# A change to a kernel

A Trainium2 kernel in raw Bass. Each change is traced through the code before it is run; then its result is given, and at the end why.

## The inputs

From the reference program:

~~~python
kernel_name = 'mk_early_fusion_embed_d1_tok_img768_r4_24fd2d'
~~~

The reference program's inputs, by name, type and shape:

~~~text
x: float32 [64, 3, 84, 84]
x_txt: int32 [64, 32]
L0_tok_w0: float32 [12, 3, 3, 3]
L0_tok_s0: float32 [12]
L0_tok_b0: float32 [12]
L0_tok_wdw: float32 [588, 1, 3, 3]
L0_tok_sdw: float32 [588]
L0_tok_bdw: float32 [588]
L0_tok_wpw: float32 [588, 12, 1, 1]
L0_tok_spw: float32 [588]
L0_tok_bpw: float32 [588]
L0_tok_w1: float32 [48, 12, 4, 4]
L0_tok_s1: float32 [48]
L0_tok_b1: float32 [48]
L0_tok_w2: float32 [48, 48, 2, 2]
L0_tok_s2: float32 [48]
L0_tok_b2: float32 [48]
L0_tok_w3: float32 [192, 48, 2, 2]
L0_tok_s3: float32 [192]
L0_tok_b3: float32 [192]
L0_txt_embedding: float32 [50257, 192]
L0_txt_pos_encoding: float32 [1, 512, 192]
L0_txt_ln_g: float32 [4, 192]
L0_txt_ln_b: float32 [4, 192]
L0_txt_in_w: float32 [4, 576, 192]
L0_txt_conv_w: float32 [4, 288, 1, 3]
L0_txt_dt_w: float32 [4, 288, 288]
L0_txt_dt_b: float32 [4, 288]
L0_txt_out_w: float32 [4, 192, 288]
L0_txt_layer_scale: float32 [4, 192]
L0_txt_final_g: float32 [192]
L0_txt_final_b: float32 [192]
L0_attn_W_qkv: float32 [192, 4608]
L0_attn_b_qkv: float32 [4608]
L0_attn_W_proj: float32 [1536, 192]
L0_attn_b_proj: float32 [192]
L0_ffn_Wr: float32 [8, 192]
L0_ffn_Wi: float32 [8, 768, 192]
L0_ffn_bi: float32 [8, 768]
L0_ffn_Wo: float32 [8, 192, 768]
L0_ffn_bo: float32 [8, 192]
~~~

## The kernel

This version passes the check below. Parts that the changes do not touch are left out, as marked.

~~~python
from contextlib import ExitStack
import concourse.bass as bass
from concourse import mybir
F32 = mybir.dt.float32
F32R = mybir.dt.float32r
BF16 = mybir.dt.bfloat16
I32 = mybir.dt.int32
U32 = mybir.dt.uint32
ALU = mybir.AluOpType
ACT = mybir.ActivationFunctionType
AX_X = mybir.AxisListType.X
BATCH = 64
D = 192
HALF = D // 2
TEXT_LEN = 32
IMG_LEN = 25
SEQ = IMG_LEN + TEXT_LEN
TOKENS = BATCH * SEQ
EPS = 1e-5
LN2 = 0.6931471805599453
LAYERS = 4
# ... lines 22 to 25 left out
def text_stage(nc, io, wait_carrier):
# ... lines 27 to 33 left out
    IN, C = 2 * DI_CHUNKS, DI_CHUNKS
    with ExitStack() as ctx:
        def sb(name, shape, dt=F32):
            return ctx.enter_context(nc.sbuf_tensor("txt_sb_" + name, shape, dt))
        def ps(name, shape):
            return ctx.enter_context(nc.psum_tensor("txt_ps_" + name, shape, F32))
        def sem(name):
            return ctx.enter_context(nc.semaphore("txt_" + name))
# ... lines 42 to 48 left out
        taps = sb("taps", [HALF, LAYERS, C, 3])
# ... lines 50 to 74 left out
        const_loaded = sem("const_loaded")
# ... lines 76 to 103 left out
        scaled = sem("scaled")
        final_ready = sem("final_ready")
        h_stored = sem("h_stored")
# ... lines 107 to 402 left out
HEADS = 8
TILES = TOKENS // PAIR
SCALING = float(D) ** 0.5
def attention_stage(nc, io, rows, wait_carrier):
    GB = 4
    GT = GB * SEQ
# ... lines 409 to 411 left out
    BLOCKS = 2 * HEADS // 2 * 3
# ... lines 413 to 415 left out
    STAGES = 3
    PART = 4
# ... lines 418 to 421 left out
    BIG, SMALL = 128, D - 128
    PIECES_AT = ((0,), (1, 2), (3,), (4, 5))
    with ExitStack() as ctx:
        def sb(name, shape, dt=F32):
            return ctx.enter_context(nc.sbuf_tensor("att_sb_" + name, shape, dt))
        def ps(name, shape):
            return ctx.enter_context(nc.psum_tensor("att_ps_" + name, shape, F32))
        def sem(name):
            return ctx.enter_context(nc.semaphore("att_" + name))
# ... lines 431 to 469 left out
        const_loaded = sem("const_loaded")
# ... lines 471 to 645 left out
        def _(pe):
# ... lines 647 to 689 left out
            def turn_probs(b, j):
# ... lines 691 to 696 left out
                last.then_inc(probs_turned, 1)
            def mix_values(b, j):
# ... lines 699 to 706 left out
                mm.then_inc(out_done, 1)
            def project_out(pair, pair_par):
# ... lines 709 to 715 left out
                mm.then_inc(proj_done, 1)
# ... lines 717 to 746 left out
            pe.wait_ge(const_loaded, 16 * 4)
# ... lines 748 to 762 left out
        def _(act):
# ... lines 764 to 767 left out
            def take_blocks(group, par, blocks):
                for blk in blocks:
# ... lines 770 to 777 left out
                    if third < 2:
                        act.activation(wide[:, 2 * cp + third, :], slot, ACT.Identity,
                                       bias=qk_b[:, blk:blk + 1]).then_inc(ring_read, 1)
                    else:
                        act.activation(narrow[:, 2 * cp, :], slot[0:SMALL, :], ACT.Identity,
                                       bias=qk_b[0:SMALL, blk:blk + 1])
                        act.activation(narrow[:, 2 * cp + 1, :], slot[SMALL:128, :], ACT.Identity,
                                       bias=qk_b[SMALL:128, blk:blk + 1]).then_inc(ring_read, 1)
            def take_mixed(b, pair, j):
# ... lines 787 to 793 left out
                for odd in range(2):
                    last = act.activation(outT_rest[odd * SMALL:(odd + 1) * SMALL, pair_par, :, tokens],
                                          mixed[0:SMALL, 1, odd:HEADS:2, :], ACT.Copy)
                last.then_inc(outT_ready, 1)
# ... lines 798 to 813 left out
            act.wait_ge(const_loaded, 16 * 4)
# ... lines 815 to 823 left out
        def _(dve):
# ... lines 825 to 854 left out
            def add_residual(pair, par, t):
                dve.wait_ge(proj_done, pair + 1)
                dve.tensor_tensor(h1[:, par, t, :], h1[:, par, t, :], proj_ps[:, 0:D], ALU.add).then_inc(h1_ready, 1)
# ... lines 858 to 866 left out
            def out_normalise(tile, par, t):
                dve.wait_ge(out_rstd_ready, tile + 1)
                dve.sem_inc(wait_carrier, 1)
                dve.tensor_scalar(rows[:, bass.ds(tile, 1), 0:D].rearrange("p t d -> p (t d)"), h1[:, par, t, :],
                                  out_mv[:, 0:1], out_rstd[:, 0:1], ALU.subtract, ALU.mult).then_inc(out_normed, 1)
# ... lines 872 to 886 left out
            def body(group, par, k):
                for j in range(GB):
# ... lines 889 to 914 left out
                    dve.tensor_reduce(row_sum[:], p, AX_X, ALU.add).then_inc(sum_step, 1)
                    dve.wait_ge(sum_step, b * 3 + 1)
                    dve.tensor_scalar(sum_scaled[:], row_sum[:], SCALING, None, ALU.mult).then_inc(sum_step, 1)
# ... lines 918 to 920 left out
                    dve.tensor_tensor(p, p, wide(inv_sum), ALU.mult).then_inc(probs_ready, 1)
# ... lines 922 to 929 left out
            dve.wait_ge(const_loaded, 16 * 4)
# ... lines 931 to 942 left out
            take_turned_probs(BATCH - 1)
            dve.wait_ge(h_biased, groups)
            add_residual(TILES - 1, 1, 1)
            out_statistics(TILES - 1, 1, 1)
            out_normalise(TILES - 1, 1, 1)
IMG = 84
GRID = 7
REG = IMG // GRID
C0, C1, C2 = 3, 12, 48
SETS = 10
PER_SET = 5
UNITS = 4
UI = 8
IN_ROWS = PER_SET * C0 * 3
# ... lines 957 to 962 stand in the diff
    Y0 = 2 + (REG + 2) * ROW_Y0
    RPX = REG * REG
    PIX = UI * RPX
    TAPS, SPOTS = 16, 9
    OUT = IMG // 4
    KEPT = OUT - 1
    BI = 2 * UI
# ... lines 970 to 999 stand in the diff
        def ps(name, shape):
            return ctx.enter_context(nc.psum_tensor("img_ps_" + name, shape, F32))
        def sem(name):
            return ctx.enter_context(nc.semaphore("img_" + name))
        eye = sb("eye", [128, 64])
        w0 = sb("w0", [128, 3, 64])
# ... lines 1006 to 1015 stand in the diff
        y0 = sb("y0", [128, 2, UNITS, Y0])
        y0_swapped = sb("y0_swapped", [128, Y0])
        diag = sb("diag", [128, 2, 9, 64])
        acc = sb("acc", [128, ACCS, PIX])
        y1 = sb("y1", [128, 2, PIX])
        y1_pe = sb("y1_pe", [128, 2, PIX // 2])
# ... lines 1022 to 1040 stand in the diff
        dw_tap = sem("dw_tap")
        dw_done = sem("dw_done")
        y1_ready = sem("y1_ready")
        pw_done = sem("pw_done")
# ... lines 1045 to 1055 stand in the diff
        def full_half(h):
            return slice(64 * h, 64 * h + 64)
        def shifted(tile, ky, kx):
            at = ky * ROW_Y0 + kx
            return tile[:, at:at + REG * ROW_Y0].rearrange("p (y g c) -> p y g c", g=UI, c=PITCH)
        def images(lanes, s, i, first, ky, kx):
            return shifted(y0[lanes, s % 2, i], ky, kx)[:, :, first:first + 2, 0:REG]
        def window(s, i, ky, kx):
            return shifted(y0[:, s % 2, i], ky, kx).rearrange("p y g c -> p (y g) c")[:, :, 0:REG]
        def by_tap(lanes, j, bank):
            return y2[lanes, 2 * j + bank].rearrange("p (d n) -> p d n", d=4)[:, :, 0:2 * REG * 3].rearrange(
# ... lines 1067 to 1074 stand in the diff
            def load_x(n):
                if n >= UNITS * SETS:
                    return
                s, i = divmod(n, UNITS)
                if n >= 2:
                    before = divmod(n - 2, UNITS)
                    sp.wait_ge(ring_filled, ring_at["conv0", before[0], before[1], 1] + 1)
# ... lines 1082 to 1088 stand in the diff
                sp.wait_ge(taps_stored[b], 32 * (s + 1))
                if s >= 1:
                    sp.wait_ge(ring_filled, ring_at["conv1", s - 1, b] + 1)
                src = io["img_taps"][b].rearrange("h (r k c) (t n) -> k c t (h r) n", k=2, c=C1 // 2, t=TAPS)
                for k in range(2):
                    sp.dma_start(cols[:, b, k], src[k].rearrange("c t r n -> (c t) r n")).then_inc(cols_loaded[b], 16)
# ... lines 1095 to 1111 stand in the diff
                at = UNITS * (s + 1) + 2
                load_x(at)
                load_x(at + 1)
                if s >= 1:
                    store_taps(s - 1, 0)
                load_x(at + 2)
                if s >= 1:
                    load_cols(s - 1, 0)
                if s < SETS:
                    swap(s)
                if s >= 1:
                    store_taps(s - 1, 1)
# ... lines 1124 to 1145 stand in the diff
                k = ring_at[use]
                if k >= 2:
                    pe.wait_ge(ring_emptied, k - 1)
                return ring[:, k % 2]
            def conv0(s, i):
                n = UNITS * s + i
                pe.wait_ge(x_loaded[n % 2], 32 * (n // 2 + 1))
                for j in range(2):
                    out = enter("conv0", s, i, j)
                    for dx in range(3):
                        for h, c in QUADS:
                            at = (4 * j + 2 * c) * XI
                            rows = x[64 * h:64 * h + IN_ROWS, n % 2, at:at + 2 * XI].rearrange("p (r c) -> p r c", c=REG + 2)
                            mm = pe.matmul(out[full_half(c), h, 0:2 * RPX], w0[64 * h:64 * h + IN_ROWS, dx, :],
                                           rows[:, :, dx:dx + REG], start=(dx == 0), stop=(dx == 2))
# ... lines 1161 to 1167 stand in the diff
                    for c, h in QUADS:
                        mm = pe.matmul(out[full_half(h), c, 0:2 * RPX], diag[half(c), s % 2, t, :],
# ... lines 1170 to 1180 stand in the diff
                else:
                    pe.wait_ge(y1_ready, PE_UNIT * s + i + 1)
                for j in range(2):
                    for c, h in QUADS:
                        w = pw_w[half(c), 0, s, :]
                        at = 4 * j + 2 * h
                        if i == PE_UNIT:
                            src = y1_pe[half(c), j, 2 * h * RPX:(2 * h + 2) * RPX].rearrange("p (y g c) -> p y g c", g=2, c=REG)
                        else:
                            src = y1[half(c), (PE_UNIT * s + i) % 2].rearrange("p (y g c) -> p y g c", g=UI, c=REG)[:, :, at:at + 2]
                        pe.matmul(by_tap(full_half(h), j, c), w, split_x(src), start=True, stop=False)
                    for c, h in QUADS:
                        if i == PE_UNIT and c != h:
                            src = shifted(y0_swapped[half(c)], 1, 1)[:, :, 4 * j + 2 * c:4 * j + 2 * c + 2, 0:REG]
                        elif i == PE_UNIT:
                            src = images(half(c), s, i, 4 * j + 2 * c, 1, 1)
                        else:
                            src = images(half(c), s, i, 4 * j + 2 * h, 1, 1)
                        mm = pe.matmul(by_tap(full_half(h), j, c), eye[half(c), :], split_x(src), start=False, stop=True)
                mm.then_inc(pw_done, 1)
            def conv1(s, b):
                pe.wait_ge(cols_loaded[b], 32 * (s + 1))
                out = enter("conv1", s, b)
                for bank in range(2):
                    for k in range(2):
                        for side in range(2):
                            spots = cols[:, b, k, side * PER_SET:(side + 1) * PER_SET, bank * UI * SPOTS:(bank + 1) * UI * SPOTS]
# ... lines 1208 to 1255 stand in the diff
                for j in range(2):
# ... lines 1257 to 1263 stand in the diff
            def gelu_depthwise(s, i):
                m = PE_UNIT * s + i
# ... lines 1266 to 1285 stand in the diff
                    src = y2[:].rearrange("p b (d n) -> p b d n", d=4)[:, :, :, 0:2 * REG * 3].rearrange(
                        "p b d (g v w e) -> p w b d g v e", v=3, w=4, e=3)[:, dy]
                    last = act.activation(dst, src, ACT.Gelu, bias=par[:, s, P_BPW:P_BPW + 1])
                last.then_inc(taps_ready, 1)
            def take_conv1(s, b):
                k = ring_at["conv1", s, b]
                act.wait_ge(ring_filled, k + 1)
                for bank in range(2):
                    src = ring[:, k % 2, bank, 0:PER_SET * UI * SPOTS].rearrange("p (f y x) -> p f y x", y=3, x=3 * PER_SET)
                    at = b * BI + bank * UI
                    for ry in range(GRID):
                        r0, r1 = max(PER_SET * s, GRID * ry), min(PER_SET * (s + 1), GRID * (ry + 1))
                        if r0 >= r1:
                            continue
                        ny, x0 = min(3, KEPT - 3 * ry), 3 * (r0 - GRID * ry)
                        nx, from_x = min(3 * (r1 - r0), KEPT - x0), 3 * (r0 - PER_SET * s)
                        dst = z1[:, at:at + UI].rearrange("p f (y x) -> p f y x", x=KEPT)[:, :, 3 * ry:3 * ry + ny, x0:x0 + nx]
# ... lines 1303 to 1346 stand in the diff
                        m = PE_UNIT * s + i
                        out = acc[:, m % ACCS, :].rearrange("p (n c) -> p n c", c=REG)
                        w = par[:, s, P_DW + 3 * ky + kx:P_DW + 3 * ky + kx + 1]
                        src = window(s, i, ky, kx)
                        if k == 0:
                            dve.wait_ge(ring_emptied, ring_at["conv0", s, i, 1] + 1)
                            if m >= ACCS:
                                dve.wait_ge(y1_ready, m - ACCS + 1)
                            done = dve.tensor_scalar(out, src, w, None, ALU.mult)
                        else:
# ... lines 1357 to 1370 stand in the diff
ROW = D + 2
SLOT = 128
SLOTS = (2 * TOKENS + EXPERTS * (SLOT - 1)) // SLOT
REGION = TOKENS + SLOT
SPARE = EXPERTS * REGION
def routing_stage(nc, io, best, slots):
    BT = ROUTE_TILES
    NB = TILES // BT
    BE = BT * EXPERTS
    with ExitStack() as ctx:
        def sb(name, shape, dt=F32):
            return ctx.enter_context(nc.sbuf_tensor("rt_sb_" + name, shape, dt))
        def ps(name, shape):
            return ctx.enter_context(nc.psum_tensor("rt_ps_" + name, shape, F32))
        def sem(name):
            return ctx.enter_context(nc.semaphore("rt_" + name))
# ... lines 1387 to 1394 left out
        zeros = sb("zeros", [128, D])
        pad_rows = sb("pad_rows", [128, ROW])
        second = sb("second", [PAIR, TILES, ROW])
        rows = (best, second)
        xnT = sb("xnT", [HALF, 2, 2, PAIR])
        logits = sb("logits", [PAIR, TILES, EXPERTS])
        top = sb("top", [PAIR, TILES, 8])
# ... lines 1402 to 1408 left out
        before = sb("before", [PAIR, TILES + 1, EXPERTS])
# ... lines 1410 to 1431 left out
        const_loaded = sem("const_loaded")
# ... lines 1433 to 1456 left out
        def _(sp):
            for dst, name in ((ident, "ident"), (router_w, "router_w"), (earlier, "earlier"), (token_no, "token_no"),
                              (pad_no, "pad_no"), (region_at, "region_at"), (slot_no, "slot_no")):
                sp.dma_start(dst[:], io[name]).then_inc(const_loaded, 16)
            sp.wait_ge(consts_set, 3)
            sp.dma_start(io["out"][TOKENS:TOKENS + SLOT], zeros[:]).then_inc(zeros_stored, 16)
# ... lines 1463 to 1465 left out
            for e in range(EXPERTS):
                at = sp.value_load(pad_at[0:1, e:e + 1], min_val=e * REGION, max_val=e * REGION + TOKENS)
                sp.dma_start(io["dispatch"][bass.ds(at, SLOT), :], pad_rows[:]).then_inc(pads_stored, 16)
# ... lines 1469 to 1471 left out
        def _(pool):
            pool.iota(number[:], pattern=[[1, EXPERTS]], base=0, channel_multiplier=0,
                      allow_small_or_imprecise_dtypes=True).then_inc(consts_set, 1)
            pool.memset(zeros[:], 0.0).then_inc(consts_set, 1)
            pool.memset(pad_rows[:], 0.0).then_inc(consts_set, 1)
            pool.wait_ge(consts_set, 3)
            def dispatch(b):
# ... lines 1479 to 1482 left out
                for t in range(b * BT, (b + 1) * BT):
                    for k in range(2):
                        pool.indirect_dma_start(io["dispatch"], bass.IndirectOffsetOnAxis(dest[:, k, t:t + 1], 0),
                                                rows[k][:, t, :], None).then_inc(scattered, 16)
# ... lines 1487 to 1490 left out
        def _(pe):
            pe.wait_ge(const_loaded, 16 * 7)
            def turn(t):
                if t >= 2:
                    pe.wait_ge(xnT_ready, t - 1)
                for h in range(2):
                    last = pe.transpose(turned_ps[:, t % 2, h * PAIR:(h + 1) * PAIR],
                                        best[:, t, h * HALF:(h + 1) * HALF], ident[0:PAIR, 0:PAIR])
                last.then_inc(turned, 1)
            def logits_of(t):
# ... lines 1501 to 1504 left out
                for h in range(2):
                    mm = pe.matmul(logits_ps[:, b % 2, i * EXPERTS:(i + 1) * EXPERTS], xnT[:, t % 2, h, :],
                                   router_w[:, h, :], start=(h == 0), stop=(h == 1))
                mm.then_inc(logits_done, 1)
            def count(b):
                at = slice(b * BT, (b + 1) * BT)
# ... lines 1511 to 1529 left out
        def _(act):
            def ratio_of(b):
                at = slice(b * BT, (b + 1) * BT)
                act.wait_ge(gap_ready, b + 1)
                act.activation(ratio[:, at], gap[:, at], ACT.Exp).then_inc(ratio_ready, 1)
# ... lines 1535 to 1544 left out
        def _(dve):
# ... lines 1546 to 1551 left out
            def route(b):
# ... lines 1553 to 1561 left out
                dve.tensor_tensor(gap[:, at], top[:, at, 1], top[:, at, 0], ALU.subtract).then_inc(gap_ready, 1)
# ... lines 1563 to 1570 left out
                dve.tensor_tensor(either[:, at], picked[:, 0], picked[:, 1], ALU.add).then_inc(either_ready, 1)
# ... lines 1572 to 1582 left out
                dve.tensor_tensor(place[:], place_ps[:, b % 2, 0:BE].rearrange("p (t e) -> p t e", e=EXPERTS),
                                  region_at[:], ALU.add).then_inc(place_read, 1)
# ... lines 1585 to 1591 left out
                dve.tensor_copy(dest[:, :, at], dest_f[:]).then_inc(dest_ready, 1)
            dve.memset(before[:, 0, :], 0.0).then_inc(before_ready, 1)
            dve.wait_ge(before_ready, 1)
            dve.wait_ge(consts_set, 3)
            dve.wait_ge(const_loaded, 16 * 7)
# ... lines 1597 to 1628 left out
def expert_stage(nc, io, slots, wait_carrier):
# ... lines 1630 to 1633 left out
    HB = FB // 2
    with ExitStack() as ctx:
        def sb(name, shape, dt=F32):
            return ctx.enter_context(nc.sbuf_tensor("moe_sb_" + name, shape, dt))
        def ps(name, shape):
            return ctx.enter_context(nc.psum_tensor("moe_ps_" + name, shape, F32))
        def sem(name):
            return ctx.enter_context(nc.semaphore("moe_" + name))
# ... lines 1642 to 1724 left out
        def _(pool):
            def add(s, i, k):
# ... lines 1727 to 1731 left out
                pool.indirect_dma_start(io["out"], bass.IndirectOffsetOnAxis(x[:, i, D:D + 1].bitcast(U32), 0),
                                        result[:, i % 2, :], None, compute_op=ALU.add).then_inc(added, 16)
# ... lines 1734 to 1736 left out
        def _(pe):
            def turn(s, i, k):
# ... lines 1739 to 1741 left out
                for h in range(2):
                    last = pe.transpose(turned_ps[:, i % 2, h * SLOT:(h + 1) * SLOT],
                                        x[:, i, h * HALF:(h + 1) * HALF], ident[:])
                last.then_inc(turned, 1)
            def up(s, i, k):
                pe.wait_ge(up_loaded[i % 2], use_of_pair(i, k) * 32)
                pe.wait_ge(xT_ready, s + 1)
                for b in range(2):
                    if reached(s, 2):
                        pe.wait_ge(hidden_ready, (s - 2) * FB + (b + 1) * HB)
                    for m in range(b * HB, (b + 1) * HB):
                        for h in range(2):
                            mm = pe.matmul(up_ps[:, (i % 2) * 2 + b, (m - b * HB) * SLOT:(m - b * HB + 1) * SLOT],
                                           up_w[:, i % 2, h, m * 128:(m + 1) * 128], xT[:, i % 2, h, :],
                                           start=(h == 0), stop=(h == 1))
                    mm.then_inc(up_done, 1)
            def down_of(s, i, k):
# ... lines 1759 to 1762 left out
                for m in range(FB):
                    mm = pe.matmul(down_ps[:, i % 2, 0:D], hidden[:, i % 2, m, :],
                                   down[:, i % 2, m * D:(m + 1) * D], start=(m == 0), stop=(m == FB - 1))
                mm.then_inc(down_done, 1)
# ... lines 1767 to 1787 left out
        def _(act):
            def gelu(s, i, k):
# ... lines 1790 to 1792 left out
                for m in range(FB):
                    if m % HB == 0:
                        act.wait_ge(up_done, s * 2 + (m // HB + 1))
                    act.activation(hidden[:, i % 2, m, :],
                                   up_ps[:, (i % 2) * 2 + m // HB, (m % HB) * SLOT:(m % HB + 1) * SLOT], ACT.Gelu,
                                   bias=up_b[:, i % 2, m:m + 1]).then_inc(hidden_ready, 1)
            over_slots(act, gelu)
        @block.vector
        def _(dve):
# ... lines 1802 to 1807 left out
            def weigh(s, i, k):
# ... lines 1809 to 1812 left out
                dve.tensor_tensor(biased[:, i % 2], down_ps[:, i % 2, 0:D], down[:, i % 2, FB * D:(FB + 1) * D],
                                  ALU.add).then_inc(bias_added, 1)
# ... lines 1815 to 1838 left out
def build_program(nc, io):
    with nc.semaphore("wait_carrier") as wait_carrier:
        image_stage(nc, io, wait_carrier)
        text_stage(nc, io, wait_carrier)
        with nc.sbuf_tensor("slots", [1, 3, SLOTS], I32) as slots:
            with nc.sbuf_tensor("rows", [PAIR, TILES, ROW], F32) as rows:
                attention_stage(nc, io, rows, wait_carrier)
                routing_stage(nc, io, rows, slots)
            expert_stage(nc, io, slots, wait_carrier)
def _layouts(a):
# ... lines 1849 to 1876 left out
    pw = a["L0_attn_W_proj"].reshape(HEADS, D, D)
# ... lines 1878 to 1886 left out
        for dy in range(3):
# ... lines 1888 to 1896 left out
    out["img_x"] = img_x.reshape(SETS * UNITS, 2, IN_ROWS, UI * XI)
    w0 = np.zeros((2, 64, 3, 64), f)
    for r in range(PER_SET):
        w0[:, r * 9:(r + 1) * 9, :, r * C1:(r + 1) * C1] = a["L0_tok_w0"].transpose(1, 2, 3, 0).reshape(9, 3, C1)
    out["img_w0"] = w0.reshape(128, 3, 64)
    def on_lanes(v):
        return np.tile(np.pad(v, ((0, 64 - LANES), (0, 0))), (2, 1))
    out["img_sb0"] = on_lanes(np.tile(np.stack([a["L0_tok_s0"], a["L0_tok_b0"]], 1), (PER_SET, 1)))
    def by_region(v):
        return np.pad(v.reshape(GRID * GRID, C1, -1), ((0, 1), (0, 0), (0, 0))).reshape(SETS, LANES, -1)
    par = np.concatenate([by_region(a["L0_tok_wdw"]), by_region(a["L0_tok_sdw"]), by_region(a["L0_tok_bdw"]), by_region(a["L0_tok_bpw"])], 2)
    out["img_par"] = on_lanes(par.transpose(1, 0, 2).reshape(LANES, -1)).reshape(128, SETS, -1)
    wpw = by_region(a["L0_tok_wpw"]).reshape(SETS, PER_SET, C1, C1)
    spw = by_region(a["L0_tok_spw"]).reshape(SETS, PER_SET, C1)
    pw = np.zeros((2, 2, 64, SETS, 64), f)
    for r in range(PER_SET):
        own = slice(r * C1, (r + 1) * C1)
# ... lines 1914 to 1933 stand in the diff
    down_b = np.broadcast_to(a["L0_ffn_bo"][:, None, :], (EXPERTS, P, D))
    out["up_b"] = a["L0_ffn_bi"].reshape(EXPERTS, F // P, P).transpose(0, 2, 1)
    out["down_w"] = np.concatenate([down_w, down_b], 2)
    out["earlier"] = np.stack([np.triu(np.ones((PAIR, PAIR)), 1), np.ones((PAIR, PAIR))], 1).astype(np.float32)
    out["token_no"] = np.arange(TOKENS, dtype=np.int32).reshape(TILES, PAIR).T
    out["pad_no"] = (TOKENS + np.arange(SLOT, dtype=np.int32))[:, None]
    starts = np.arange(EXPERTS, dtype=np.float32) * REGION
    out["region_at"] = np.broadcast_to(starts, (PAIR, ROUTE_TILES, EXPERTS))
    out["slot_no"] = np.arange(SLOTS, dtype=np.float32)[None]
    return {name: np.ascontiguousarray(v) for name, v in out.items()}
def kernel(**inputs):
# ... lines 1945 to 1949 left out
    io = {name: nc.dram_tensor("in_" + name, v.shape, mybir.dt.from_np(v.dtype), kind="ExternalInput").ap()
          for name, v in arrays.items()}
    io["out"] = nc.dram_tensor("out_dram", (TOKENS + SLOT, D), F32, kind="ExternalOutput").ap()
    io["h"] = nc.dram_tensor("h_dram", (TOKENS, D), F32).ap()
    io["v"] = nc.dram_tensor("v_dram", (TOKENS, HEADS * D), F32).ap()
    io["img_taps"] = nc.dram_tensor("img_taps_dram", (2, 2, LANES, 16 * 2 * UI * 9), F32).ap()
    io["dispatch"] = nc.dram_tensor("dispatch_dram", (SPARE + SLOT, ROW), F32).ap()
# ... lines 1957 to 1959 left out
~~~

## The check

Each version is built for the chip and then run in the instruction-level simulator with its race detector on. The run must end, and the outputs must be finite and agree with the reference within bounds. A version can fail by a data race, a semaphore race, a deadlock, NaN or inf, wrong values, a read of memory that it has not written, or a refusal by the build. The simulator fills memory that was never written with NaN and refuses most reads of bytes that still belong to an earlier tile.

## Change 1, to the kernel above

~~~diff
--- before.py
+++ after.py
@@ -957,6 +957,7 @@
 LANES = PER_SET * C1
 XI = REG * (REG + 2)
 PE_UNIT = UNITS - 1
+ONES_ROW = (1.0, 16.0)
 def image_stage(nc, io, wait_carrier):
     PITCH = REG + 1
     ROW_Y0 = UI * PITCH
@@ -970,30 +971,47 @@
     RUN = BI * SPOTS
     P_DW, P_SDW, P_BDW, P_BPW, P_LEN = 0, 9, 10, 11, 12
     ORDER = [(1, 1)] + [(i // 3, i % 3) for i in range(9) if i != 4]
-    ACCS = 4
+    ACCS = 5
+    OUT_X = 5
     QUADS = [(0, 0), (0, 1), (1, 0), (1, 1)]
-    ring_at = {}
+    LAST = SETS - 1
+    LATE = 3
+    STRIP = OUT_X * BATCH // 4
+    CONV2_AFTER = {4: 0, 6: 1, 7: 2}
+    ring_at, pw_at = {}, {}
     def enter_ring(*use):
         ring_at[use] = len(ring_at)
+    def enter_pw(s, i):
+        pw_at[s, i] = len(pw_at)
     for i in range(UNITS):
         for j in range(2):
             enter_ring("conv0", 0, i, j)
-    for s in range(SETS + 1):
+    for s in range(SETS):
         if s >= 1:
             enter_ring("dw", s - 1, 0)
         if s >= 2:
-            enter_ring("conv1", s - 2, 1)
+            enter_ring("conv1", s - 2, 0)
+        if s - 1 in CONV2_AFTER:
+            enter_ring("conv3", CONV2_AFTER[s - 1])
         for i in range(UNITS):
             if s >= 1 and i == 2:
                 enter_ring("dw", s - 1, 1)
+                if s >= 2:
+                    enter_ring("conv1", s - 2, 1)
+            if s >= 1:
+                enter_pw(s - 1, i)
             if s + 1 < SETS:
                 for j in range(2):
                     enter_ring("conv0", s + 1, i, j)
-        if s >= 1:
-            enter_ring("conv1", s - 1, 0)
-    enter_ring("conv1", SETS - 1, 1)
-    def pw_at(s, i):
-        return UNITS * s + i
+        if s in CONV2_AFTER:
+            enter_ring("conv2", CONV2_AFTER[s])
+    for j in range(2):
+        enter_ring("dw", LAST, j)
+    for i in (PE_UNIT, 0, 1, 2):
+        enter_pw(LAST, i)
+    for use in (("conv1", LAST - 1, 0), ("conv1", LAST - 1, 1), ("conv2", LATE), ("conv1", LAST, 0), ("conv3", LATE),
+                ("conv1", LAST, 1), ("conv2", LATE + 1), ("conv3", LATE + 1)):
+        enter_ring(*use)
     with ExitStack() as ctx:
         def sb(name, shape, dt=F32):
             return ctx.enter_context(nc.sbuf_tensor("img_sb_" + name, shape, dt))
@@ -1006,10 +1024,10 @@
         sb0 = sb("sb0", [128, 2])
         w1 = sb("w1", [96, 2, 64])
         sb1 = sb("sb1", [128, 2])
-        w2 = sb("w2", [128, 4, 128])
+        w2 = sb("w2", [128, 4, 64])
         sb2 = sb("sb2", [128, 2])
         w3 = sb("w3", [128, 4, D])
-        sb3 = sb("sb3", [128, 2, D])
+        scale3 = sb("scale3", [128, D])
         par = sb("par", [128, SETS, P_LEN])
         pw_w = sb("pw_w", [128, 2, SETS, 64])
         x = sb("x", [128, 2, UI * XI])
@@ -1022,19 +1040,18 @@
         taps = sb("taps", [128, 2, TAPS, RUN])
         cols = sb("cols", [96, 2, 2, 2 * PER_SET, RUN])
         z1 = sb("z1", [128, BATCH // 2, KEPT * KEPT])
+        z2 = sb("z2", [128, 2, 4, 2 * STRIP])
+        tok = sb("tok", [STRIP, 2, 2, 2, D])
         ring = ps("ring", [128, 2, 2, 512])
         y2 = ps("y2", [128, 4, 512])
-        tok = y0[0:4 * IMG_LEN].rearrange("p a u n -> p (a u n)")[:, 0:16 * D].rearrange("p (n d) -> p n d", d=D)
-        scaled = acc[0:4 * IMG_LEN].rearrange("p a n -> p (a n)")[:, 0:4 * D].rearrange("p (n d) -> p n d", d=D)
-        z2 = taps[:].rearrange("p b t n -> p (b t n)")[:, 0:4 * 32 * IMG_LEN].rearrange("p (t n) -> p t n", t=4)
         x_loaded = [sem(f"x_loaded_{b}") for b in range(2)]
         conv0_weights_loaded = sem("conv0_weights_loaded")
         par_loaded = sem("par_loaded")
         const_loaded = sem("const_loaded")
         even_pads_set = sem("even_pads_set")
         odd_pads_set = sem("odd_pads_set")
-        pw_scaled = sem("pw_scaled")
-        diag_ready = sem("diag_ready")
+        weights_scaled = sem("weights_scaled")
+        diag_loaded = [sem("diag_loaded_even"), sem("diag_loaded_odd")]
         ring_filled = sem("ring_filled")
         ring_emptied = sem("ring_emptied")
         y0_swap_done = sem("y0_swap_done")
@@ -1045,11 +1062,6 @@
         taps_ready = sem("taps_ready")
         taps_stored = [sem("taps_stored_0"), sem("taps_stored_1")]
         cols_loaded = [sem("cols_loaded_0"), sem("cols_loaded_1")]
-        conv2_done = sem("conv2_done")
-        z2_ready = sem("z2_ready")
-        conv3_done = sem("conv3_done")
-        tok_scaled = sem("tok_scaled")
-        tok_ready = sem("tok_ready")
         h_stored = sem("h_stored")
         def half(h):
             return slice(64 * h, 64 * h + LANES)
@@ -1067,8 +1079,6 @@
                 "p d (g y e) -> p g y e d", g=2, e=3)
         def split_x(view):
             return view.rearrange("p y g (e d) -> p g y e d", d=4)
-        def last_ps(n):
-            return y2[0:4 * IMG_LEN, n % 4, 0:D]
         block = ctx.enter_context(nc.Block())
         @block.sync
         def _(sp):
@@ -1082,7 +1092,7 @@
                 for h in range(2):
                     sp.dma_start(x[64 * h:64 * h + IN_ROWS, n % 2], io["img_x"][n, h]).then_inc(x_loaded[n % 2], 16)
             def store_taps(s, b):
-                sp.wait_ge(taps_ready, pw_at(s, 2 * b + 1) + 1)
+                sp.wait_ge(taps_ready, max(pw_at[s, 2 * b], pw_at[s, 2 * b + 1]) + 1)
                 for h in range(2):
                     sp.dma_start(io["img_taps"][b, h], taps[half(h), b].rearrange("p t n -> p (t n)")).then_inc(taps_stored[b], 16)
             def load_cols(s, b):
@@ -1095,17 +1105,30 @@
             def swap(s):
                 sp.wait_ge(ring_emptied, ring_at["conv0", s, PE_UNIT, 1] + 1)
                 if s >= 1:
-                    sp.wait_ge(pw_done, pw_at(s - 1, PE_UNIT) + 1)
+                    sp.wait_ge(pw_done, pw_at[s - 1, PE_UNIT] + 1)
                 for h in range(2):
                     sp.dma_start(y0_swapped[half(h)], y0[half(1 - h), s % 2, PE_UNIT]).then_inc(y0_swap_done, 16)
+            def load_diag(s):
+                if s >= 2:
+                    sp.wait_ge(ring_filled, ring_at["dw", s - 2, 1] + 1)
+                sp.dma_start(diag[:, s % 2], io["img_diag"][s]).then_inc(diag_loaded[s % 2], 16)
+            def store_tokens(k):
+                sp.wait_ge(ring_emptied, ring_at["conv3", k] + 1)
+                rows = io["h"].rearrange("(a c f t) d -> a c f t d", a=2, c=2, t=SEQ)
+                for c in range(2):
+                    for a in range(2):
+                        sp.dma_start(rows[a, c, :, k * OUT_X:(k + 1) * OUT_X], tok[:, k % 2, c, a].rearrange("(f t) d -> f t d", t=OUT_X)
+                                     ).then_inc(h_stored, 16)
             load_x(0)
             for dst, name in ((w0, "img_w0"), (sb0, "img_sb0")):
                 sp.dma_start(dst[:], io[name]).then_inc(conv0_weights_loaded, 16)
             load_x(1)
-            for dst, name in ((par, "img_par"), (pw_w, "img_pw"), (eye, "img_eye")):
+            for dst, name in ((par, "img_par"), (pw_w, "img_pw"), (w3, "img_w3"), (scale3, "img_scale3")):
                 sp.dma_start(dst[:], io[name]).then_inc(par_loaded, 16)
-            for dst, name in ((w1, "img_w1"), (sb1, "img_sb1"), (w2, "img_w2"), (sb2, "img_sb2"), (w3, "img_w3"), (sb3, "img_sb3")):
+            for dst, name in ((eye, "img_eye"), (w1, "img_w1"), (sb1, "img_sb1"), (w2, "img_w2"), (sb2, "img_sb2")):
                 sp.dma_start(dst[:], io[name]).then_inc(const_loaded, 16)
+            load_diag(0)
+            load_diag(1)
             for n in range(2, 2 + UNITS):
                 load_x(n)
             for s in range(SETS + 1):
@@ -1124,22 +1147,19 @@
                 load_x(at + 3)
                 if s >= 1:
                     load_cols(s - 1, 1)
-            rows = io["h"].rearrange("(a q g t) d -> q g t a d", a=2, g=4, t=SEQ)
-            for q in range(8):
-                sp.wait_ge(tok_ready, 2 * q + 2)
-                for g in range(4):
-                    sp.dma_start(rows[q, g, 0:IMG_LEN], tok[g * IMG_LEN:(g + 1) * IMG_LEN, 2 * q:2 * q + 2, :]).then_inc(h_stored, 16)
-            sp.wait_ge(h_stored, 16 * 32)
+                if 2 <= s + 1 < SETS:
+                    load_diag(s + 1)
+                if s - 1 in CONV2_AFTER:
+                    store_tokens(CONV2_AFTER[s - 1])
+            store_tokens(LATE)
+            store_tokens(LATE + 1)
+            sp.wait_ge(h_stored, 16 * 4 * OUT_X)
         @block.gpsimd
         def _(pool):
             pool.memset(y0[:, 1].rearrange("p u n -> p (u n)"), 0.0).then_inc(odd_pads_set, 1)
-            pool.wait_ge(par_loaded, 48)
-            pool.tensor_tensor(pw_w[:, 0], pw_w[:, 0], pw_w[:, 1], ALU.mult).then_inc(pw_scaled, 1)
-            for s in range(SETS):
-                if s >= 2:
-                    pool.wait_ge(ring_filled, ring_at["dw", s - 2, 1] + 1)
-                pool.tensor_tensor(diag[:, s % 2], eye[:].unsqueeze(1).to_broadcast([128, 9, 64]),
-                                   par[:, s, P_DW:P_DW + 9].unsqueeze(2).to_broadcast([128, 9, 64]), ALU.mult).then_inc(diag_ready, 1)
+            pool.wait_ge(par_loaded, 64)
+            pool.tensor_tensor(pw_w[:, 0], pw_w[:, 0], pw_w[:, 1], ALU.mult).then_inc(weights_scaled, 1)
+            pool.tensor_tensor(w3[:], w3[:], scale3[:].unsqueeze(1).to_broadcast([128, 4, D]), ALU.mult).then_inc(weights_scaled, 1)
         @block.tensor
         def _(pe):
             def enter(*use):
@@ -1161,7 +1181,7 @@
                     mm.then_inc(ring_filled, 1)
             def depthwise(s, j):
                 if j == 0:
-                    pe.wait_ge(diag_ready, s + 1)
+                    pe.wait_ge(diag_loaded[s % 2], 16 * (s // 2 + 1))
                     pe.wait_ge(ring_emptied, ring_at["conv0", s, PE_UNIT, 1] + 1)
                 out = enter("dw", s, j)
                 for t in range(9):
@@ -1170,11 +1190,11 @@
                                        images(half(c), s, PE_UNIT, 4 * j + 2 * h, t // 3, t % 3), start=(t == 0), stop=(t == 8))
                 mm.then_inc(ring_filled, 1)
             def pointwise(s, i):
-                m = pw_at(s, i)
+                m = pw_at[s, i]
                 if m >= 1:
                     pe.wait_ge(taps_ready, m)
                 if m == 0:
-                    pe.wait_ge(pw_scaled, 1)
+                    pe.wait_ge(weights_scaled, 2)
                 if i == PE_UNIT:
                     pe.wait_ge(ring_emptied, ring_at["dw", s, 1] + 1)
                     pe.wait_ge(y0_swap_done, 32 * (s + 1))
@@ -1208,48 +1228,60 @@
                             mm = pe.matmul(out[full_half(side), bank, 0:PER_SET * UI * SPOTS].rearrange("p (n r e) -> p r n e", r=PER_SET, e=3),
                                            w1[:, k, :], spots.rearrange("p r (n e) -> p r n e", e=3), start=(k == 0), stop=(k == 1))
                 mm.then_inc(ring_filled, 1)
+            def conv2(k):
+                out = enter("conv2", k)
+                z = z1[:].rearrange("p f (y x) -> p y f x", x=KEPT)
+                for t in range(4):
+                    for a, c in QUADS:
+                        y = 4 * k + t // 2
+                        mm = pe.matmul(out[full_half(c), a, 0:4 * STRIP], w2[full_half(a), t, :],
+                                       z[full_half(a), y:y + 3:2, 16 * c:16 * c + 16, t % 2:t % 2 + 19:2], start=(t == 0), stop=(t == 3))
+                mm.then_inc(ring_filled, 1)
+            def conv3(k):
+                pe.wait_ge(ring_emptied, ring_at["conv2", k] + 1)
+                out = enter("conv3", k)
+                for a in range(2):
+                    for t in range(4):
+                        for c in range(2):
+                            mm = pe.matmul(out[0:STRIP, c, a * D:(a + 1) * D], z2[full_half(c), k % 2, t, a * STRIP:(a + 1) * STRIP],
+                                           w3[full_half(c), t, :], start=(t == 0), stop=(t == 3))
+                mm.then_inc(ring_filled, 1)
             pe.wait_ge(conv0_weights_loaded, 32)
             for i in range(UNITS):
                 conv0(0, i)
-            pe.wait_ge(const_loaded, 16 * 6)
-            for s in range(SETS + 1):
+            pe.wait_ge(const_loaded, 16 * 5)
+            for s in range(SETS):
                 if s >= 1:
                     depthwise(s - 1, 0)
                 if s >= 2:
-                    conv1(s - 2, 1)
+                    conv1(s - 2, 0)
+                if s - 1 in CONV2_AFTER:
+                    conv3(CONV2_AFTER[s - 1])
                 for i in range(UNITS):
+                    if s >= 1 and i == 2:
+                        depthwise(s - 1, 1)
+                        if s >= 2:
+                            conv1(s - 2, 1)
                     if s >= 1:
-                        if i == 2:
-                            depthwise(s - 1, 1)
                         pointwise(s - 1, i)
                     if s + 1 < SETS:
                         conv0(s + 1, i)
-                if s >= 1:
-                    conv1(s - 1, 0)
-            conv1(SETS - 1, 1)
-            z = z1[:].rearrange("p b (y x) -> p b y x", x=KEPT)
-            for i in range(8):
-                if i == 0:
-                    pe.wait_ge(ring_emptied, len(ring_at))
-                if i >= 4:
-                    pe.wait_ge(z2_ready, i - 3)
-                for t in range(4):
-                    mm = pe.matmul(ring[:, i // 2 % 2, i % 2, 0:400], w2[:, t, :],
-                                   z[:, 4 * i:4 * i + 4, t // 2:t // 2 + 19:2, t % 2:t % 2 + 19:2],
-                                   start=(t == 0), stop=(t == 3))
-                mm.then_inc(conv2_done, 1)
-            for n in range(16):
-                q, a = divmod(n, 2)
-                pe.wait_ge(z2_ready, q + 1)
-                if n == 0:
-                    pe.wait_ge(taps_ready, UNITS * SETS)
-                if n >= 4:
-                    pe.wait_ge(tok_scaled, n - 3)
-                at = q * 4 * IMG_LEN
-                for t in range(4):
-                    mm = pe.matmul(last_ps(n), z2[64 * a:64 * a + 64, t, at:at + 4 * IMG_LEN],
-                                   w3[64 * a:64 * a + 64, t, :], start=(t == 0), stop=(t == 3))
-                mm.then_inc(conv3_done, 1)
+                if s in CONV2_AFTER:
+                    conv2(CONV2_AFTER[s])
+            depthwise(LAST, 0)
+            depthwise(LAST, 1)
+            pointwise(LAST, PE_UNIT)
+            conv1(LAST - 1, 0)
+            pointwise(LAST, 0)
+            pointwise(LAST, 1)
+            conv1(LAST - 1, 1)
+            pointwise(LAST, 2)
+            conv2(LATE)
+            conv1(LAST, 0)
+            conv3(LATE)
+            conv1(LAST, 1)
+            conv2(LATE + 1)
+            conv3(LATE + 1)
         @block.scalar
         def _(act):
             def take_conv0(s, i):
@@ -1257,7 +1289,7 @@
                     k = ring_at["conv0", s, i, j]
                     act.wait_ge(ring_filled, k + 1)
                     if s >= 2 and j == 0:
-                        act.wait_ge(pw_done, pw_at(s - 2, i) + 1)
+                        act.wait_ge(pw_done, pw_at[s - 2, i] + 1)
                     dst = shifted(y0[:, s % 2, i], 1, 1)[:, :, 4 * j:4 * j + 4, 0:REG].rearrange("p y (h g) c -> p h g y c", h=2)
                     src = ring[:, k % 2, :, 0:2 * RPX].rearrange("p h (g y c) -> p h g y c", y=REG, c=REG)
                     act.activation(dst, src, ACT.Gelu, scale=sb0[:, 0:1], bias=sb0[:, 1:2]).then_inc(ring_emptied, 1)
@@ -1266,20 +1298,20 @@
                 act.wait_ge(dw_done, m + 1)
                 if m >= 2:
                     before = divmod(m - 2, PE_UNIT)
-                    act.wait_ge(pw_done, pw_at(*before) + 1)
+                    act.wait_ge(pw_done, pw_at[before] + 1)
                 act.activation(y1[:, m % 2, :], acc[:, m % ACCS, :], ACT.Gelu, scale=par[:, s, P_SDW:P_SDW + 1],
                                bias=par[:, s, P_BDW:P_BDW + 1]).then_inc(y1_ready, 1)
             def take_depthwise(s, j):
                 k = ring_at["dw", s, j]
                 act.wait_ge(ring_filled, k + 1)
                 if s >= 1 and j == 0:
-                    act.wait_ge(pw_done, pw_at(s - 1, PE_UNIT) + 1)
+                    act.wait_ge(pw_done, pw_at[s - 1, PE_UNIT] + 1)
                 act.activation(y1_pe[:, j].rearrange("p (b n) -> p b n", b=2), ring[:, k % 2, :, 0:2 * RPX], ACT.Gelu,
                                scale=par[:, s, P_SDW:P_SDW + 1], bias=par[:, s, P_BDW:P_BDW + 1]).then_inc(ring_emptied, 1)
             def make_taps(s, i):
                 b, at = i // 2, i % 2 * UI * SPOTS
-                act.wait_ge(pw_done, pw_at(s, i) + 1)
-                if i % 2 == 0 and s >= 1:
+                act.wait_ge(pw_done, pw_at[s, i] + 1)
+                if s >= 1:
                     act.wait_ge(taps_stored[b], 32 * s)
                 for dy in range(4):
                     dst = taps[:, b, 4 * dy:4 * dy + 4, at:at + UI * SPOTS].rearrange("p d (b g v e) -> p b d g v e", b=4, v=3, e=3)
@@ -1303,44 +1335,69 @@
                         last = act.activation(dst, src[:, :, 0:ny, from_x:from_x + nx], ACT.Gelu,
                                               scale=sb1[:, 0:1], bias=sb1[:, 1:2])
                 last.then_inc(ring_emptied, 1)
+            def take_conv2(k):
+                act.wait_ge(ring_filled, ring_at["conv2", k] + 1)
+                for a in range(2):
+                    src = ring[:, ring_at["conv2", k] % 2, a, 0:4 * STRIP].rearrange("p (d n e) -> p d n e", d=2, e=2)
+                    dst = z2[:, k % 2, :, a * STRIP:(a + 1) * STRIP].rearrange("p (d e) n -> p d n e", d=2)
+                    last = act.activation(dst, src, ACT.Gelu, scale=sb2[:, 0:1], bias=sb2[:, 1:2])
+                last.then_inc(ring_emptied, 1)
+            def take_conv3(k):
+                act.wait_ge(ring_filled, ring_at["conv3", k] + 1)
+                if k >= 2:
+                    act.wait_ge(h_stored, 16 * 4 * (k - 1))
+                act.activation(tok[:, k % 2].rearrange("p c a d -> p c (a d)"), ring[0:STRIP, ring_at["conv3", k] % 2, :, 0:2 * D],
+                               ACT.Identity).then_inc(ring_emptied, 1)
             act.wait_ge(conv0_weights_loaded, 32)
             act.wait_ge(even_pads_set, 1)
             for i in range(UNITS):
                 take_conv0(0, i)
             act.wait_ge(odd_pads_set, 1)
-            act.wait_ge(par_loaded, 48)
-            act.wait_ge(const_loaded, 16 * 6)
-            for s in range(SETS + 1):
+            act.wait_ge(par_loaded, 64)
+            act.wait_ge(const_loaded, 16 * 5)
+            for s in range(SETS):
                 if s >= 1:
                     gelu_depthwise(s - 1, 0)
                     take_depthwise(s - 1, 0)
                     gelu_depthwise(s - 1, 1)
                 if s >= 2:
-                    take_conv1(s - 2, 1)
+                    take_conv1(s - 2, 0)
+                if s - 1 in CONV2_AFTER:
+                    take_conv3(CONV2_AFTER[s - 1])
                 for i in range(UNITS):
+                    if s >= 1 and i == 2:
+                        take_depthwise(s - 1, 1)
+                        if s >= 2:
+                            take_conv1(s - 2, 1)
                     if s >= 1:
-                        if i == 2:
-                            take_depthwise(s - 1, 1)
                         make_taps(s - 1, i)
                     if s + 1 < SETS:
                         take_conv0(s + 1, i)
                     if s >= 1 and i == 0:
                         gelu_depthwise(s - 1, 2)
-                if s >= 1:
-                    take_conv1(s - 1, 0)
-            take_conv1(SETS - 1, 1)
-            for i in range(8):
-                act.wait_ge(conv2_done, i + 1)
-                src = ring[:, i // 2 % 2, i % 2, 0:400].rearrange("p (a d x e) -> p d a x e", d=2, x=5, e=2)
-                at = 4 * i * IMG_LEN
-                dst = z2[:, :, at:at + 4 * IMG_LEN].rearrange("p (d e) (a x) -> p d a x e", d=2, x=5)
-                for dy in range(2):
-                    last = act.activation(dst[:, dy], src[:, dy], ACT.Gelu, scale=sb2[:, 0:1], bias=sb2[:, 1:2])
-                last.then_inc(z2_ready, 1)
+                if s in CONV2_AFTER:
+                    take_conv2(CONV2_AFTER[s])
+            take_depthwise(LAST, 0)
+            take_depthwise(LAST, 1)
+            make_taps(LAST, PE_UNIT)
+            gelu_depthwise(LAST, 0)
+            gelu_depthwise(LAST, 1)
+            take_conv1(LAST - 1, 0)
+            make_taps(LAST, 0)
+            gelu_depthwise(LAST, 2)
+            make_taps(LAST, 1)
+            take_conv1(LAST - 1, 1)
+            make_taps(LAST, 2)
+            take_conv2(LATE)
+            take_conv1(LAST, 0)
+            take_conv3(LATE)
+            take_conv1(LAST, 1)
+            take_conv2(LATE + 1)
+            take_conv3(LATE + 1)
         @block.vector
         def _(dve):
             dve.memset(y0[:, 0].rearrange("p u n -> p (u n)"), 0.0).then_inc(even_pads_set, 1)
-            dve.wait_ge(par_loaded, 48)
+            dve.wait_ge(par_loaded, 64)
             for s in range(SETS):
                 for k, (ky, kx) in enumerate(ORDER):
                     for i in range(PE_UNIT):
@@ -1357,14 +1414,6 @@
                             dve.wait_ge(dw_tap, 8 * PE_UNIT * s + PE_UNIT * (k - 1) + i + 1)
                             done = dve.scalar_tensor_tensor(out, src, w, out, ALU.mult, ALU.add)
                         done.then_inc(dw_tap if k < 8 else dw_done, 1)
-            for n in range(16):
-                dve.wait_ge(conv3_done, n + 1)
-                if n >= 4:
-                    dve.wait_ge(tok_ready, n - 3)
-                rows = slice(0, 4 * IMG_LEN)
-                dve.tensor_tensor(scaled[:, n % 4, :], last_ps(n), sb3[rows, 0, :], ALU.mult).then_inc(tok_scaled, 1)
-                dve.wait_ge(tok_scaled, n + 1)
-                dve.tensor_tensor(tok[:, n, :], scaled[:, n % 4, :], sb3[rows, 1, :], ALU.add).then_inc(tok_ready, 1)
 EXPERTS = 8
 F = 768
 ROUTE_TILES = 4
@@ -1914,20 +1963,30 @@
         pw[0, :, own, :, own] = wpw[:, r].transpose(2, 0, 1)
         pw[1, :, own, :, own] = spw[None, :, r]
     out["img_pw"] = pw.transpose(1, 2, 0, 3, 4).reshape(128, 2, SETS, 64)
+    diag = np.zeros((SETS, 2, 64, 9, 64), f)
+    for lane in range(LANES):
+        diag[:, :, lane, :, lane] = par[:, None, lane, :9]
+    out["img_diag"] = diag.reshape(SETS, 128, 9, 64)
     out["img_eye"] = on_lanes(np.eye(LANES, 64, dtype=f))
     w1 = a["L0_tok_w1"].transpose(1, 2, 3, 0).reshape(2, 96, C2).transpose(1, 0, 2)
     out["img_w1"] = np.pad(w1, ((0, 0), (0, 0), (0, 64 - C2)))
     def padded_pair(s, b):
         return np.tile(np.pad(np.stack([s, b], 1), ((0, 64 - C2), (0, 0))), (2, 1))
     out["img_sb1"] = padded_pair(a["L0_tok_s1"], a["L0_tok_b1"])
-    out["img_sb2"] = padded_pair(a["L0_tok_s2"], a["L0_tok_b2"])
-    w2 = np.zeros((2, 64, 4, 2, 64), f)
-    for k in range(2):
-        w2[k, :C2, :, k, :C2] = a["L0_tok_w2"].transpose(1, 2, 3, 0).reshape(C2, 4, C2)
-    out["img_w2"] = w2.reshape(128, 4, 128)
-    w3 = np.pad(a["L0_tok_w3"].transpose(1, 2, 3, 0).reshape(C2, 4, D), ((0, 64 - C2), (0, 0), (0, 0)))
+    sb2 = padded_pair(a["L0_tok_s2"], a["L0_tok_b2"])
+    sb2[[C2, 64 + C2]] = ONES_ROW
+    out["img_sb2"] = sb2
+    w2 = np.zeros((64, 4, 64), f)
+    w2[:C2, :, :C2] = a["L0_tok_w2"].transpose(1, 2, 3, 0).reshape(C2, 4, C2)
+    out["img_w2"] = np.tile(w2, (2, 1, 1))
+    w3 = np.zeros((64, 4, D), f)
+    w3[:C2] = a["L0_tok_w3"].transpose(1, 2, 3, 0).reshape(C2, 4, D)
+    w3[C2, 0] = a["L0_tok_b3"]
     out["img_w3"] = np.tile(w3, (2, 1, 1))
-    out["img_sb3"] = np.broadcast_to(np.stack([a["L0_tok_s3"], a["L0_tok_b3"]])[None], (128, 2, D))
+    scale3 = np.ones((64, D), f)
+    scale3[:C2] = a["L0_tok_s3"]
+    scale3[C2] = 1 / ONES_ROW[1]
+    out["img_scale3"] = np.tile(scale3, (2, 1))
     out["router_w"] = a["L0_ffn_Wr"].reshape(EXPERTS, 2, HALF).transpose(2, 1, 0)
     out["up_w"] = a["L0_ffn_Wi"].reshape(EXPERTS, F, 2, HALF).transpose(0, 3, 2, 1).reshape(EXPERTS, HALF, 2 * F)
     down_w = a["L0_ffn_Wo"].reshape(EXPERTS, D, F // P, P).transpose(0, 3, 2, 1).reshape(EXPERTS, P, -1)
~~~

### Trace

1. The diff, hunk by hunk.
 - `ONES_ROW`, `ACCS` 4 to 5, `OUT_X`, `LAST`, `LATE`, `STRIP = 5*64//4 = 80`, `CONV2_AFTER = {4:0, 6:1, 7:2}`; new orders in `ring_at` and in `pw_at`, now a dict.
 - SBUF: `w2` halves, `sb3` becomes `scale3`, and `z2` and `tok` become tensors of their own. The `conv2_done`, `z2_ready`, `conv3_done`, `tok_*` semaphores go; `weights_scaled` and `diag_loaded[2]` come.
 - SP: `store_taps` waits on a max; `load_diag` and `store_tokens` are new; const loads are regrouped.
 - Pool: diag building goes; `w3` is scaled.
 - PE: `conv2` and `conv3` use the ring; a new tail order; `pe.wait_ge(ring_emptied, len(ring_at))` is removed.
 - ACT: `take_conv2`, `take_conv3`, a new tail, `make_taps` waits on every i. DVE: the final scaling is removed.
 - Host: `img_diag`, `w2`, `w3`, `sb2`, `scale3`.

2. Do PE and ACT walk the ring in `ring_at` order? For trip s the table gives dw(s-1,0), conv1(s-2,0), conv3, then conv0(s+1,0..1), dw(s-1,1), conv1(s-2,1), conv0(s+1,2..3), conv2. PE and ACT both follow this. The tail of the table is dw(9,0), dw(9,1), conv1(8,0), conv1(8,1), conv2(3), conv1(9,0), conv3(3), conv1(9,1), conv2(4), conv3(4). Both engines' tails take these in that order, so the slot parity and the counts agree.

3. Are the `pw_at` orders right? The last trip enters 3, 0, 1, 2, giving pw_at[9,3]=36, [9,0]=37, [9,1]=38, [9,2]=39. PE and ACT use the same order. `store_taps(9,0)` waits `taps_ready` 39, `store_taps(9,1)` waits 40; both cover their two units. `gelu_depthwise(9,2)` has m=29, before=(9,0), and waits `pw_done` 38, which `pointwise(9,0)` supplies without needing that gelu. `make_taps(9,3)` waits `taps_stored[1]` 288, met by the store of s=8.

4. Can SP lock up? Trip s loads x for s+1 units 2 and 3 behind conv0(s+1,0) and (s+1,1), which PE reaches with x already loaded. `load_cols(s-1,0)` waits for conv1(s-2,0), at the start of PE trip s. `swap(s)` waits for `pw_done` of (s-1,3), which needs `swap(s-1)`. `load_diag(s+1)` waits for dw(s-1,1), in PE trip s, and is needed in trip s+2. `store_tokens(0)` in trip 5 waits for conv3(0), near the start of PE trip 5. In the tail, conv1(9,0) needs `cols_loaded[0]` 320, from SP trip 10, behind conv1(8,0), which is earlier on PE. No cycle is found.

5. Constants. `par_loaded` takes four DMAs, 64; `const_loaded` five, 80. `w3` and `scale3` are in the first group, so Pool reads them after 64. PE waits `weights_scaled` 2 before pointwise 0, ahead of every conv3. `diag_loaded[s%2]` is waited at 16*(s//2+1), and the next load of that parity follows dw(s-2,1), so one DMA at a time feeds it. GpSimd touches SBUF only.

6. Shapes and values. conv2 writes 4*80=320 fp32 columns, within a 512-column bank. conv3 writes 2*192=384 columns; the group of a=0 is closed before a=1 starts in the same bank, so clearing the written bits loses nothing, as the Trainium skill's PSUM page describes. Ones row: lane 48 has zero weights, scale 1 and bias 16, so gelu gives 16; `w3[C2,0]` is b3/16, giving b3. This agrees with the removed bias add. `acc` with five slots still waits `y1_ready` m-4.

7. z2 and tok reuse. `take_conv2(k)` overwrites z2[k%2] last read by conv3(k-2), whose `ring_filled` was already awaited in `take_conv3(k-2)`. `take_conv3(k)` waits `h_stored` 64*(k-1), and the total is 16*4*5=320. The store's source, `tok[...].rearrange("(f t) d -> f t d")`, steps partitions in its second dimension. The DMA page of the Trainium skill warns that such a pattern builds but mis-addresses on the chip. Whether the two leading dimensions are merged or split on lowering is not printed, so this stays a secondary risk.

8. Who orders z1? `take_conv1(s,b)` on ACT writes it; `conv2(k)` on PE reads rows 4k..4k+3, all 20 columns, images 16c..16c+15 per half. The only wait in conv2 is inside `enter`: `if k >= 2: pe.wait_ge(ring_emptied, k - 1)`. This proves ring uses 0..k-2 emptied, not use k-1. Mid-run: conv2(0) at s=4 reads rows 0..3, region rows 0 and 1, regions 0..13, sets 0..2. conv1(2,1) stands before conv0(5,2) and conv0(5,3), at least four uses back, so `enter` covers it. conv2(1) at s=6 needs regions up to 20, set 4 = s-2. conv2(2) at s=7 needs regions up to 27, set 5 = s-2. These close.

9. Tail, conv2(3): rows 12..15. Row 15 belongs to ry=5, regions 35..41; regions 40 and 41 are in set 8. For s=8, ry=5: r0=40, x0=15, so `take_conv1(8,1)` writes rows 15..17, columns 15..19, images 16..31. conv2(3) reads row 15 at t=2,3 (y=13, rows 13 and 15), with c=1 taking those images. conv1(8,1) is ring use k-1 of conv2(3), so `enter` does not cover it. Does something between help? `pointwise(LAST, 2)` waits `taps_ready` 39, met by `make_taps(9,1)`, and `y1_ready` 30, met by `gelu_depthwise(9,2)`. On ACT both stand before `take_conv1(LAST - 1, 1)`. Neither orders the take, so the suspicion holds.

10. Tail, conv2(4): rows 16..19 need set 9. `conv1(LAST, 1)` comes directly before `conv2(LATE + 1)`, again use k-1. `enter` waits only for conv3(3) to be emptied, which ACT does before `take_conv1(LAST, 1)`. PE can therefore start reading rows 18 and 19 as soon as its own conv1 matmuls are issued, while ACT must first see them filled and then write z1. Here there is no intervening pointwise. The old code had `pe.wait_ge(ring_emptied, len(ring_at))` before its first conv2; the new code has no counterpart.

11. Could the engines' own order save it? PE reads and ACT writes are on different engines, and the architecture page of the Trainium skill says these synchronise only through semaphores. conv3's wait on `ring_at["conv2", k] + 1` comes after the read.

12. Ranking. The unordered ACT write and PE read of z1, at conv2(3) and again at conv2(4), follow from printed lines on every schedule. The bytes may also be unwritten when read, but the missing order itself is what a race detector meets. The partition-split token source is less certain. The forecast is a data race on `z1`.

Verdict before the run: it fails with a data race (chance of passing: 5 in 100).

### Result

The version was refused by the build.

~~~text
AssertionError: ran out of SBUF while allocating tensor img_sb_z2 (dt.float32[128, 2, 4, 160]); need 5120B, have 3328B (base=226016, top=229344)
  line 2016, in kernel: build_program(nc, io)
  line 1890, in build_program: image_stage(nc, io, wait_carrier)
  line 1043, in image_stage: z2 = sb("z2", [128, 2, 4, 2 * STRIP])
  line 1017, in sb: return ctx.enter_context(nc.sbuf_tensor("img_sb_" + name, shape, dt))
~~~

## Trying a fix

The message puts `z2` at 2 * 4 * 160 fp32, 5120 bytes a partition, with 3328 left. The change set this off by giving `z2` and `tok` memory of their own; before, they were views of `taps` and `y0`. `tok` comes next and takes 8 * 192 * 4 = 6144 bytes, so both need 11264. A repair must save 7936 bytes. `conv3(k - 1)` precedes `conv2(k)` everywhere, so one `z2` buffer suffices: 640 words, exactly `pw_w[:, 1]`, dead after Pool's scaling. One `tok` buffer is 3072 bytes; `take_conv3(k)` must then await store k - 1. This keeps `ACCS = 5`, whose reversal alone frees only 4608. Steps 8 to 11 also name a `z1` race, which the late `conv2` calls need a wait to close.

~~~diff
--- before.py
+++ after.py
@@ -1041,6 +1041,6 @@
         cols = sb("cols", [96, 2, 2, 2 * PER_SET, RUN])
         z1 = sb("z1", [128, BATCH // 2, KEPT * KEPT])
-        z2 = sb("z2", [128, 2, 4, 2 * STRIP])
-        tok = sb("tok", [STRIP, 2, 2, 2, D])
+        z2 = pw_w[:, 1].rearrange("p s c -> p (s c)").rearrange("p (t n) -> p t n", t=4)
+        tok = sb("tok", [STRIP, 2, 2, D])
         ring = ps("ring", [128, 2, 2, 512])
         y2 = ps("y2", [128, 4, 512])
@@ -1118,5 +1118,5 @@
                 for c in range(2):
                     for a in range(2):
-                        sp.dma_start(rows[a, c, :, k * OUT_X:(k + 1) * OUT_X], tok[:, k % 2, c, a].rearrange("(f t) d -> f t d", t=OUT_X)
+                        sp.dma_start(rows[a, c, :, k * OUT_X:(k + 1) * OUT_X], tok[:, c, a].rearrange("(f t) d -> f t d", t=OUT_X)
                                      ).then_inc(h_stored, 16)
             load_x(0)
@@ -1231,4 +1231,6 @@
             def conv2(k):
                 out = enter("conv2", k)
+                if k >= LATE:
+                    pe.wait_ge(ring_emptied, ring_at["conv2", k])
                 z = z1[:].rearrange("p f (y x) -> p y f x", x=KEPT)
                 for t in range(4):
@@ -1244,5 +1246,5 @@
                     for t in range(4):
                         for c in range(2):
-                            mm = pe.matmul(out[0:STRIP, c, a * D:(a + 1) * D], z2[full_half(c), k % 2, t, a * STRIP:(a + 1) * STRIP],
+                            mm = pe.matmul(out[0:STRIP, c, a * D:(a + 1) * D], z2[full_half(c), t, a * STRIP:(a + 1) * STRIP],
                                            w3[full_half(c), t, :], start=(t == 0), stop=(t == 3))
                 mm.then_inc(ring_filled, 1)
@@ -1340,12 +1342,12 @@
                 for a in range(2):
                     src = ring[:, ring_at["conv2", k] % 2, a, 0:4 * STRIP].rearrange("p (d n e) -> p d n e", d=2, e=2)
-                    dst = z2[:, k % 2, :, a * STRIP:(a + 1) * STRIP].rearrange("p (d e) n -> p d n e", d=2)
+                    dst = z2[:, :, a * STRIP:(a + 1) * STRIP].rearrange("p (d e) n -> p d n e", d=2)
                     last = act.activation(dst, src, ACT.Gelu, scale=sb2[:, 0:1], bias=sb2[:, 1:2])
                 last.then_inc(ring_emptied, 1)
             def take_conv3(k):
                 act.wait_ge(ring_filled, ring_at["conv3", k] + 1)
-                if k >= 2:
-                    act.wait_ge(h_stored, 16 * 4 * (k - 1))
-                act.activation(tok[:, k % 2].rearrange("p c a d -> p c (a d)"), ring[0:STRIP, ring_at["conv3", k] % 2, :, 0:2 * D],
+                if k >= 1:
+                    act.wait_ge(h_stored, 16 * 4 * k)
+                act.activation(tok[:].rearrange("p c a d -> p c (a d)"), ring[0:STRIP, ring_at["conv3", k] % 2, :, 0:2 * D],
                                ACT.Identity).then_inc(ring_emptied, 1)
             act.wait_ge(conv0_weights_loaded, 32)
~~~

With `z2` a view, only 3072 of the 3328 bytes are asked for. The `h_stored` wait covers every store issued so far, so no uncounted increment is in flight; SP reaches store k - 1 without needing `take_conv3(k)`. The two late `conv2` calls wait for every earlier ring use, which ACT empties without needing them. The main remaining risk is the store's partition-split source, kept as it was, along with values that no earlier run has checked. Chance of passing: 77 in 100.

The patched version was refused by the build.

~~~text
AssertionError: Cannot rearrange SBTensorHandle or PSumTensorHandle across different partitions
  line 1892, in build_program: image_stage(nc, io, wait_carrier)
  line 1083, in image_stage: @block.sync
  line 1153, in _: store_tokens(CONV2_AFTER[s - 1])
  line 1120, in store_tokens: sp.dma_start(rows[a, c, :, k * OUT_X:(k + 1) * OUT_X], tok[:, c, a].rearrange("(f t) d -> f t d", t=OUT_X)
~~~

### A second try, on top of the first

The first try's fault is gone: allocation passes and the build reaches `store_tokens`. The space error had hidden a second fault, in a line whose split came with the change. The message refuses `tok[:, c, a].rearrange("(f t) d -> f t d", t=OUT_X)`: dim 0 of `tok` is its 80 partitions, and the split makes 16 by 5 of them. Step 7 had doubted this source but ranked it second. The partitions run image first, token second, so one token's 16 images lie five apart. Slices of whole adjacent partitions avoid the split. Writing `z2` columns as token first, image second, in `take_conv2`, makes `conv3` put token t on partitions 16t to 16t + 15. Each k then takes 2 * 5 stores, so the counts become 160 per k and 800 in all.

~~~diff
--- before.py
+++ after.py
@@ -1115,9 +1115,9 @@
             def store_tokens(k):
                 sp.wait_ge(ring_emptied, ring_at["conv3", k] + 1)
-                rows = io["h"].rearrange("(a c f t) d -> a c f t d", a=2, c=2, t=SEQ)
+                rows = io["h"].rearrange("(a c f t) d -> c t f a d", a=2, c=2, t=SEQ)
+                per = STRIP // OUT_X
                 for c in range(2):
-                    for a in range(2):
-                        sp.dma_start(rows[a, c, :, k * OUT_X:(k + 1) * OUT_X], tok[:, c, a].rearrange("(f t) d -> f t d", t=OUT_X)
-                                     ).then_inc(h_stored, 16)
+                    for t in range(OUT_X):
+                        sp.dma_start(rows[c, k * OUT_X + t], tok[t * per:(t + 1) * per, c]).then_inc(h_stored, 16)
             load_x(0)
             for dst, name in ((w0, "img_w0"), (sb0, "img_sb0")):
@@ -1154,5 +1154,5 @@
             store_tokens(LATE)
             store_tokens(LATE + 1)
-            sp.wait_ge(h_stored, 16 * 4 * OUT_X)
+            sp.wait_ge(h_stored, 16 * 2 * OUT_X * OUT_X)
         @block.gpsimd
         def _(pool):
@@ -1341,12 +1341,13 @@
                 act.wait_ge(ring_filled, ring_at["conv2", k] + 1)
                 for a in range(2):
-                    src = ring[:, ring_at["conv2", k] % 2, a, 0:4 * STRIP].rearrange("p (d n e) -> p d n e", d=2, e=2)
-                    dst = z2[:, :, a * STRIP:(a + 1) * STRIP].rearrange("p (d e) n -> p d n e", d=2)
-                    last = act.activation(dst, src, ACT.Gelu, scale=sb2[:, 0:1], bias=sb2[:, 1:2])
+                    src = ring[:, ring_at["conv2", k] % 2, a, 0:4 * STRIP].rearrange("p (d f x e) -> p d f x e", d=2, x=OUT_X, e=2)
+                    for dy in range(2):
+                        dst = z2[:, 2 * dy:2 * dy + 2, a * STRIP:(a + 1) * STRIP].rearrange("p e (x f) -> p f x e", x=OUT_X)
+                        last = act.activation(dst, src[:, dy], ACT.Gelu, scale=sb2[:, 0:1], bias=sb2[:, 1:2])
                 last.then_inc(ring_emptied, 1)
             def take_conv3(k):
                 act.wait_ge(ring_filled, ring_at["conv3", k] + 1)
                 if k >= 1:
-                    act.wait_ge(h_stored, 16 * 4 * k)
+                    act.wait_ge(h_stored, 16 * 2 * OUT_X * k)
                 act.activation(tok[:].rearrange("p c a d -> p c (a d)"), ring[0:STRIP, ring_at["conv3", k] % 2, :, 0:2 * D],
                                ACT.Identity).then_inc(ring_emptied, 1)
~~~

Each store now takes [16, 2, 192] from adjacent partitions and writes the same shape to `h`, so no partition is split. `conv3` only carries the column order through, and every image and token keeps its row. The `h_stored` waits, 160 * k and 800, count whole stores. The new risks are the reordered `z2` view and ten smaller DMAs for each k; beyond them, races or wrong values may still lie hidden, since no run has yet passed the build. Chance of passing: 80 in 100.

The patched version passed the check.

The run confirms that the patched version builds and agrees with the reference; it was not run on a chip. The patch cures the shortage and the refused split. It gives up the second buffers of `z2` and `tok`, so `take_conv3(k)` awaits store k - 1 instead of k - 2. The late `conv2` wait follows from the code, but no run tested it alone. The token-first reorder was one choice: slices of five partitions per image would also avoid the split.

## Why change 1 failed

Every SBUF tensor from `nc.sbuf_tensor` that is open at once takes its own bytes in each partition; the Trainium skill's SBUF page gives about 208 KiB usable. A view takes none, and as views `z2`, `tok` and `scaled` were free.

The second rule: in raw Bass, as here, the partition dimension of an SBUF or PSUM tensor cannot be split by `rearrange`. The old stores only sliced it, with `tok[g * IMG_LEN:(g + 1) * IMG_LEN, 2 * q:2 * q + 2, :]`.

On a chip. The build refuses this version, so no program exists and nothing reaches a chip.

The trace in hindsight. No step summed the space. Step 1 noted "`z2` and `tok` become tensors of their own" and `ACCS` 4 to 5, and steps 6 and 7 checked shapes, values, reuse and the store's source, not the space.

Every SBUF tensor of `image_stage` is printed. From `eye` through `z1` they come to 209408 B per partition. With both new tensors the sum is 220672 B, against about 208 KiB: about 7,800 B too much before any padding, so the refusal was certain.

Step 12 therefore ranked the faults wrongly, since a build refusal precedes any race. The race on `z1` in steps 9 and 10 agrees with the printed waits, but no run showed it; the patched version closes it with a wait in `conv2`.

Step 7 feared that the split token source would build and mis-address. The build refused it instead, once the space sufficed.

Step 7 also accepted `16 * 4 * (k - 1)`. With two buffers that wait leaves store k - 1 uncounted. That was not run. The patched version waits for every store begun so far.

To carry over. When a change adds or enlarges SBUF tensors, as by turning views of existing buffers into tensors of their own or adding a buffer slot, and all allocations open at once are printed, add up the bytes per partition against the roughly 208 KiB usable before tracing any ordering.
